# A change to a kernel

A Trainium2 kernel in raw Bass. Each change is traced through the code before it is run; then its result is given, and at the end why.

## The inputs

From the reference program:

~~~python
kernel_name = 'mk_seq_postln_d2_jaxref_r8_3fba18'
~~~

The reference program's inputs, by name, type and shape:

~~~text
L0_attn_x: float32 [16, 512, 128]
L0_attn_miu_x: float32 [1, 1, 128]
L0_attn_lambda_: float32 [5, 1, 1, 128]
L0_attn_A_lora: float32 [128, 160]
L0_attn_B_lora: float32 [5, 32, 128]
L0_attn_td_miu: float32 [1, 1, 128]
L0_attn_td_A: float32 [128, 64]
L0_attn_td_B: float32 [64, 128]
L0_attn_u: float32 [2, 64]
L0_attn_Wr: float32 [128, 128]
L0_attn_Wk: float32 [128, 128]
L0_attn_Wv: float32 [128, 128]
L0_attn_Wg: float32 [128, 128]
L0_attn_Wo: float32 [128, 128]
L0_attn_gn_gamma: float32 [128]
L0_attn_gn_beta: float32 [128]
L0_ffn_Wv: float32 [128, 128]
L0_ffn_bv: float32 [128]
L0_ffn_Wg: float32 [8, 128]
L0_ffn_bg: float32 [8]
L0_ffn_Wp: float32 [8, 8, 128]
L0_ffn_alpha: float32 []
L0_ffn_g_r: float32 [8]
L0_ffn_b_r: float32 [8]
L0_ffn_g_c: float32 [8]
L0_ffn_b_c: float32 [8]
L0_ffn_W1: float32 [8, 32, 128]
L0_ffn_b1: float32 [8, 32]
L0_ffn_W2: float32 [8, 128, 32]
L0_ffn_b2: float32 [8, 128]
L1_attn_W_z: float32 [128, 128]
L1_attn_b_z: float32 [128]
L1_attn_W_h: float32 [128, 128]
L1_attn_b_h: float32 [128]
L1_ffn_Wr: float32 [128, 8]
L1_ffn_br: float32 [8]
L1_ffn_W1: float32 [8, 128, 512]
L1_ffn_b1: float32 [8, 512]
L1_ffn_W2: float32 [8, 512, 128]
L1_ffn_b2: float32 [8, 128]
~~~

## The kernel

This version passes the check below. Parts that the changes do not touch are left out, as marked.

~~~python
from contextlib import ExitStack
import concourse.bass as bass
from concourse import mybir
ALU = mybir.AluOpType
ACT = mybir.ActivationFunctionType
F32 = mybir.dt.float32
U32 = mybir.dt.uint32
AX_X = mybir.AxisListType.X
P = 128
T = 512
B = 16
SUB = T // P
HEADS, HS = 2, 64
RANK = 32
MIXES = 5
TD = 64
E0, INNER, PROTO = 8, 32, 8
E1, HID = 8, 512
CAP = B * T * 2 // E1
SLOTS = E1 * CAP
LEVELS = 6
TILE = 512
EPS = 1e-5
BIG = 1.0e30
FIELDS = [
# ... lines 26 to 35 left out
WIDTH = sum(w for _, w in FIELDS)
KT = HID // P
EXPERT_WIDTH = 2 * HID + KT + P
def build_network(nc, x_t, params, masks, experts, out):
    with ExitStack() as ctx:
        def sb(name, shape, dt=F32):
            return ctx.enter_context(nc.sbuf_tensor(name, shape, dt))
        def sems(text):
            return {n: ctx.enter_context(nc.semaphore(n)) for n in text.split()}
        slots_in = nc.dram_tensor("slots_in", [SLOTS, P], F32, kind="Internal").ap()
        slots_out = nc.dram_tensor("slots_out", [SLOTS, P], F32, kind="Internal").ap()
        rows = nc.dram_tensor("rows_after_gru", [B, P, SUB, P], F32, kind="Internal").ap()
# ... lines 48 to 52 left out
        def p(name, lo=0, hi=None, parts=P):
            start, w = col[name]
            return par[0:parts, start + lo:start + (w if hi is None else hi)]
# ... lines 56 to 140 left out
            def __init__(self, tag):
                self.best = sb(tag + "best", [P, 2, SUB])
                self.equal = sb(tag + "equal", [P, SUB, E0])
                self.rank = sb(tag + "rank", [P, SUB])
                self.hot = sb(tag + "hot", [P, 2, SUB, E0])
                self.rest = sb(tag + "rest", [P, SUB, E0])
                self.gap = sb(tag + "gap", [P, SUB])
                self.ratio = sb(tag + "ratio", [P, SUB])
                self.den = sb(tag + "den", [P, SUB])
                self.share = sb(tag + "share", [P, SUB, 2])
        ffn_top, gru_top = Top2("ffn_"), Top2("gru_")
        bank = {n: ctx.enter_context(nc.psum_tensor(n, [P, T], F32))
                for n in ("mix0", "mix1", "ffn0", "ffn1", "gru0", "gru1")}
        wkv_banks = ctx.enter_context(nc.psum_tensor("wkv_banks", [P, 2 * T], F32))
# ... lines 155 to 175 left out
        def w1_of(s, m):
            return expert_par[:, s, m * P:(m + 1) * P]
        def w2_of(s, k):
            return expert_par[:, s, HID + k * P:HID + (k + 1) * P]
        def b1_of(s, m):
            return expert_par[:, s, 2 * HID + m:2 * HID + m + 1]
        def b2_of(s):
            return expert_par[:, s, 2 * HID + KT:2 * HID + KT + P]
# ... lines 184 to 202 left out
        def past(eng, signal, value):
            if not (isinstance(value, int) and value <= 0):
                eng.wait_ge(signal, value)
        def turns(eng, count, turn, peeled=1):
            for n in range(peeled):
                turn(n, n == 0, False)
            with eng.Fori(peeled, count - 1) as n:
                turn(n, False, False)
            turn(count - 1, False, True)
        def experts_sp(sp):
            def weights(e, s):
                sp.dma_start(expert_par[:, s, :], experts[e]).then_inc(w_loaded[s], 16)
            def load(g, b):
                sp.dma_start(tile_in[:, b, :, :], slot_tiles_in[g]).then_inc(slots_loaded[b], 16)
# ... lines 217 to 238 left out
            def transpose_tile(g, b):
                past(pe, sem["slot_t_ready"], g - 1)
                pe.wait_ge(slots_loaded[b], (g - b) * 8 + 16)
                for r in range(SUB):
                    last = pe.transpose(turn_banks[b][:, r * P:(r + 1) * P], tile_in[:, b, r, :], p("ident"))
                last.then_inc(sem["slot_t_ps"], 1)
# ... lines 245 to 269 left out
        def experts_act(act):
            def turn(pair, first, final):
                for u in range(tiles_turn):
                    g, b, s = pair * tiles_turn + u, u % 2, u // tiles_per
                    for m in range(KT):
                        act.wait_ge(sem["up_ps"], g * KT + m + 1)
                        if m == 0:
                            past(act, sem["down_ps"], g - 1)
                        nc.scalar.activation(act_h[:, b, m, :], up_banks[m][:, :], ACT.Gelu, bias=b1_of(s, m)).then_inc(sem["act_ready"], 1)
            act.wait_ge(w_loaded[0], 16)
            act.wait_ge(w_loaded[1], 16)
            turns(act, E1 // 2, turn)
        def experts_dve(dve):
            def take_tile(g, b):
                dve.wait_ge(sem["slot_t_ps"], g + 1)
                past(dve, sem["up_ps"], (g - 1) * KT)
                nc.vector.tensor_copy(tile_t[:, b, :], turn_banks[b][:, :]).then_inc(sem["slot_t_ready"], 1)
            take_tile(0, 0)
            def turn(pair, first, final):
                for u in range(tiles_turn):
                    g, b, s = pair * tiles_turn + u, u % 2, u // tiles_per
                    if not (final and u == tiles_turn - 1):
                        take_tile(g + 1, 1 - b)
                    dve.wait_ge(sem["down_ps"], g + 1)
                    past(dve, exp_stored[b], (g - b) * 8)
                    b2 = b2_of(s).unsqueeze(1).to_broadcast([P, SUB, P])
                    nc.vector.tensor_tensor(tile_out[:, b, :, :], down_banks[b][:, :].rearrange("p (r c) -> p r c", r=SUB), b2,
                                            ALU.add).then_inc(sem["exp_out_ready"], 1)
# ... lines 298 to 300 left out
            def turn(pair, first, final):
                for s in range(2):
                    row = pair * 2 + s
                    past(sp, sem["y_out_ready"], row - 1)
                    sp.dma_start(y_rows[:, s, :, :], rows[row]).then_inc(rows_loaded[s], 16)
                    if not (first and s == 0):
                        store(row - 1, 1 - s)
            def store(row, s):
                sp.wait_ge(sem["y_out_ready"], row + 1)
                sp.dma_start(out[row].rearrange("(c p) n -> p c n", p=P), y_out[:, s, :, :]).then_inc(out_stored[s], 16)
# ... lines 311 to 315 left out
            def gather(row, s):
                past(pool, sem["comb_ready"], row - 1)
                pool.wait_ge(sem["pick_ready"], row + 1)
                pool.sem_inc(sem["pool_passed"], 1)
                for n in range(2 * SUB):
                    nc.gpsimd.indirect_dma_start(
                        got[:, s, n, :], None, slots_out, bass.IndirectOffsetOnAxis(ap=pick[:, s, n:n + 1], axis=0),
                        bounds_check=SLOTS - 1, oob_is_err=False).then_inc(gathered[s], 16)
# ... lines 324 to 327 left out
            def turn(pair, first, final):
                for s in range(2):
                    row = pair * 2 + s
                    pool.wait_ge(sem["last_var_ready"], row + 1)
                    nc.gpsimd.tensor_tensor(last_rstd[:, s, :], last_var[:, s, :], powers[:, 0, 0:SUB], ALU.pow).then_inc(sem["last_rstd_ready"], 1)
                    if not final:
                        gather(row + 2, s)
# ... lines 335 to 337 left out
            def take_picks(row, s):
                if isinstance(row, int):
                    at = slice(row * SUB * 2, (row + 1) * SUB * 2)
                else:
                    at = bass.ds(row * (SUB * 2), SUB * 2)
                v.tensor_copy(pick_gate[:, s, :], gate_all[:, at])
                v.tensor_copy(pick[:, s, :], slot_all[:, at]).then_inc(sem["pick_ready"], 1)
# ... lines 345 to 367 left out
            def normalise(row, s, pair):
                dve.wait_ge(sem["last_rstd_ready"], row + 1)
                past(dve, out_stored[s], pair * 16)
                for c in range(SUB):
                    ins = v.tensor_scalar(y_out[:, s, c, :], y_rows[:, s, c, :], mean_var[:, s, c, 0:1], last_rstd[:, s, c:c + 1],
                                          ALU.subtract, ALU.mult)
                ins.then_inc(sem["y_out_ready"], 1)
            take_picks(0, 0)
            take_picks(1, 1)
            def turn(pair, first, final):
                for s in range(2):
                    row = pair * 2 + s
                    combine(row, s, pair)
                    if not final:
                        take_picks(row + 2, s)
                    if s == 1:
                        normalise(row - 1, 0, pair)
                    elif not first:
                        normalise(row - 1, 1, pair - 1)
# ... lines 387 to 389 left out
        ROUTER_STEPS = 27
        ROUTE_STEPS = 30
        LIVE = [(0, (1, 0, 0, 0)), (1, (1, 1, 0, 0)), (2, (1, 1, 1, 0)), (3, (1, 1, 1, 1)), None,
                (B, (0, 1, 1, 1)), (B + 1, (0, 0, 1, 1)), (B + 2, (0, 0, 0, 1))]
        STEPS = 17
        def pipeline(eng, stages):
            def turn(i, live):
                for step in range(STEPS):
                    for lag in range(4):
                        if live[lag]:
                            stages[lag](step, i - lag)
            for entry in LIVE:
                if entry is None:
                    with eng.Fori(4, B) as i:
                        turn(i, (1, 1, 1, 1))
                else:
                    turn(*entry)
        @block.sync
        def _(sp):
            sp.dma_start(par[:, :], params).then_inc(sem["params_in"], 16)
            sp.dma_start(mask[:, :, :], masks).then_inc(sem["masks_in"], 16)
            sp.wait_ge(sem["cleared"], 1)
            zero_src = zeros[:, :]
            zero_dst = slots_in.rearrange("(n p r) c -> n p (r c)", p=P, r=16)
            for n in range(SLOTS // (P * 16)):
                sp.dma_start(zero_dst[n], zero_src).then_inc(sem["zeroed_slots"], 16)
            def mix(step, j):
                if step == 0:
                    sp.wait_ge(sem["mixed_ready"], MIXES * j)
                    sp.dma_start(x_in[:, 1:T + 1], x_t[j]).then_inc(sem["x_in_loaded"], 16)
            def wkv(step, j):
                if step == 1:
                    sp.wait_ge(sem["o_ps"], j)
                    sp.dma_start(x_res[:, :], x_t[j]).then_inc(sem["x_res_loaded"], 16)
            def ffn(step, j):
                pass
            def gru(step, j):
                if step == 8:
                    sp.wait_ge(sem["rows_ready"], j + 1)
                    sp.dma_start(rows[j], x3_rows[:, :, :]).then_inc(sem["rows_stored"], 16)
            pipeline(sp, (mix, wkv, ffn, gru))
            experts_sp(sp)
            last_sp(sp)
        @block.tensor
        def _(pe):
            mm = pe.matmul
            def columns(ps, width, src, rhs):
                for c in range(SUB):
                    last = mm(ps[:, c * width:(c + 1) * width], src[:, c * P:(c + 1) * P], rhs, start=True, stop=True)
                return last
            def broadcast(ps, stat, width):
                w = P // width
                for c in range(SUB):
                    for h in range(width):
                        lhs = stat[:, c * width + h:c * width + h + 1].to_broadcast([P, w])
                        last = mm(ps[h * w:(h + 1) * w, c * P:(c + 1) * P], lhs, p("ident"), start=True, stop=True)
                return last
            pe.wait_ge(sem["params_in"], 16)
            mm(mix0[:, 0:P], p("wo"), p("centre"), start=True, stop=True)
            mm(mix0[:, P:2 * P], p("fv_raw"), p("centre"), start=True, stop=False)
            mm(mix0[:, P:2 * P], p("ident"), p("centre"), start=False, stop=True)
            for n in range(2):
                mm(mix0[:, (2 + n) * P:(3 + n) * P], p("f_w2", n * P, (n + 1) * P), p("centre"), start=True, stop=True)
            mm(mix1[0:E0, 0:P], p("f_b2"), p("centre"), start=True, stop=True)
            mm(mix1[:, P:P + 1], p("centre"), p("f_bv"), start=True, stop=True).then_inc(sem["setup_pe"], 1)
            def mix(step, j):
                if step == 2:
                    pe.wait_ge(sem["gate_ready"], j)
                    pe.wait_ge(sem["value_ready"], 3 * j)
                    pe.wait_ge(sem["x_mixed_ready"], j + 1)
                    mm(mix0[:, :], p("lora_a", 0, P), x_mixed[:, :], start=True, stop=True)
                    mm(mix1[0:RANK, :], p("lora_a", P), x_mixed[:, :], start=True, stop=True).then_inc(sem["lora_ps"], 1)
                if 3 <= step <= 7:
                    f = step - 3
                    ps = (mix0, mix1)[f % 2]
                    if f == 0:
                        pe.wait_ge(sem["lora_ready"], 2 * j + 2)
                    if f >= 2:
                        pe.wait_ge(sem["mixed_part"], MIXES * j + f - 1)
                    if f < 4:
                        lhs, rhs = p("lora_b")[f * RANK:(f + 1) * RANK], lora[f * RANK:(f + 1) * RANK, :]
                    else:
                        lhs, rhs = p("lora_b4", parts=RANK), lora4[:, :]
                    mm(ps[:, :], lhs, rhs, start=True, stop=True).then_inc(sem["miu_ps"], 1)
                if step == 8:
                    pe.wait_ge(sem["mixed_part"], MIXES * j + 5)
                    pe.wait_ge(sem["mixed_ready"], MIXES * j + 1)
                    mm(mix0[0:TD, :], p("td_a"), mixed[:, 0, :], start=True, stop=True).then_inc(sem["td_ps"], 1)
                if step == 9:
                    pe.wait_ge(sem["td_ready"], j + 1)
                    mm(mix0[:, :], p("td_b", parts=TD), td_hid[:, :], start=True, stop=True).then_inc(sem["w_ps"], 1)
                    pe.wait_ge(sem["mixed_ready"], MIXES * j + 2)
                    mm(mix1[:, :], p("wk"), mixed[:, 1, :], start=True, stop=True).then_inc(sem["k_ps"], 1)
                if step == 11:
                    pe.wait_ge(sem["exp_w_ready"], j + 1)
                    pe.wait_ge(sem["mixed_ready"], MIXES * j + 4)
                    mm(mix0[:, :], p("wr"), mixed[:, 3, :], start=True, stop=True).then_inc(sem["r_ps"], 1)
                if step == 13:
                    pe.wait_ge(sem["key_ready"], j + 1)
                    for c in range(SUB):
                        last = mm(mix1[:, c * P:(c + 1) * P], mixed[:, 2, c * P:(c + 1) * P], p("wv"), start=True, stop=True)
                    last.then_inc(sem["v_ps"], 1)
                if step == 14:
                    pe.wait_ge(sem["recep_ready"], 2 * j + 2)
                    pe.wait_ge(sem["mixed_ready"], MIXES * j + 5)
                    mm(mix0[:, :], p("wg"), mixed[:, 4, :], start=True, stop=True).then_inc(sem["g_ps"], 1)
            def wkv(step, j):
                if step <= LEVELS:
                    right = recep_u if step == 0 else recep
                    if step == 0:
                        pe.wait_ge(sem["key_ready"], j + 1)
                        pe.wait_ge(sem["recep_ready"], 2 * j + 2)
                        pe.wait_ge(sem["x1_ready"], j)
                    elif step == 1:
                        pe.wait_ge(sem["att_copied"], (LEVELS + 1) * j + 1)
                    else:
                        pe.wait_ge(sem["att_copied"], (LEVELS + 1) * j + step)
                        pe.wait_ge(sem["level_scaled"], (LEVELS + 1) * j + step - 1)
                    pe.sem_inc(sem["pe_passed"], 1)
                    for c in range(SUB):
                        for h in range(HEADS):
                            for q in range(2):
                                tok = slice(c * P + q * 64, c * P + q * 64 + 64)
                                last = mm(by_head[q * 64:q * 64 + 64, h, c, :], key[h * 64:h * 64 + 64, tok],
                                          right[h * 64:h * 64 + 64, tok], start=True, stop=True)
                    last.then_inc(sem["level_ps"], 1)
                if step == 7:
                    pe.wait_ge(sem["att_copied"], (LEVELS + 1) * (j + 1))
                    pe.wait_ge(sem["level_scaled"], (LEVELS + 1) * j + LEVELS)
                    pe.sem_inc(sem["pe_passed"], 1)
                    for c in range(SUB):
                        for h in range(HEADS):
                            last = mm(by_head[0:64, h, c, :], key[h * 64:h * 64 + 64, c * P:c * P + 64],
                                      recep[h * 64:h * 64 + 64, c * P + 64:c * P + P], start=True, stop=True)
                    last.then_inc(sem["off_ps"], 1)
                if step == 8:
                    pe.wait_ge(sem["off_ready"], j + 1)
                    pe.wait_ge(sem["level_scaled"], (LEVELS + 1) * (j + 1))
                    for c in range(SUB - 1):
                        last = pe.transpose(wkv0[:, c * P:(c + 1) * P], key[:, c * P:(c + 1) * P], p("ident"))
                    last.then_inc(sem["key_t_ps"], 1)
                    pe.wait_ge(sem["value_ready"], 3 * j + 3)
                    for c in range(SUB):
                        for h in range(HEADS):
                            lane = slice(h * 64, h * 64 + 64)
                            first, second = slice(c * P, c * P + 64), slice(c * P + 64, c * P + P)
                            mm(wkv1[lane, first], value_lo[:, c, lane], att[:, h, c, :], start=(c == 0), stop=False, skip_group_check=True)
                            mm(wkv1[lane, second], value_hi[:, c, lane], att[:, h, c, :], start=False, stop=False, skip_group_check=True)
                            last = mm(wkv1[lane, second], value_lo[:, c, lane], att_off[:, h, c, :], start=False, stop=(c == 0),
                                      skip_group_check=True)
                    last.then_inc(sem["intra_ps"], 1)
                if step == 9:
                    pe.wait_ge(sem["key_rows_ready"], j + 1)
                    for c in range(SUB - 1):
                        last = mm(wkv0[:, c * P:(c + 1) * P], key_rows[:, c, :], value[:, c, :], start=True, stop=True)
                    last.then_inc(sem["kv_ps"], 1)
                if step == 10:
                    pe.wait_ge(sem["state_ready"], j + 1)
                    for c in range(1, SUB):
                        last = mm(wkv1[:, c * P:(c + 1) * P], state[:, c - 1, :], recep[:, c * P:(c + 1) * P],
                                  start=False, stop=True, skip_group_check=True)
                    last.then_inc(sem["y_ps"], 1)
                if step == 11:
                    pe.wait_ge(sem["y_ready"], j + 1)
                    mm(wkv0[:, :], p("group_centre"), y_sb[:, :], start=True, stop=True).then_inc(sem["gn_cen_ps"], 1)
                if step == 12:
                    pe.wait_ge(sem["gn_sq_ready"], j + 1)
                    columns(wkv1, HEADS, wkv_sq, p("group_var")).then_inc(sem["gn_var_ps"], 1)
                if step == 13:
                    pe.wait_ge(sem["gn_cen_ready"], j + 1)
                    pe.wait_ge(sem["gn_rstd_ready"], j + 1)
                    broadcast(wkv0, gn_rstd, HEADS).then_inc(sem["gn_bc_ps"], 1)
                if step == 14:
                    pe.wait_ge(sem["x_res_loaded"], 16 * (j + 1))
                    pe.wait_ge(sem["gated_ready"], j + 1)
                    mm(wkv0[:, :], p("centre"), x_res[:, :], start=True, stop=False)
                    mm(wkv0[:, :], c_wo, gated[:, :], start=False, stop=True).then_inc(sem["o_ps"], 1)
                if step == 15:
                    pe.wait_ge(sem["ln1_sq_ready"], j + 1)
                    columns(wkv1, 1, wkv_sq, p("mean_col", 0, 1)).then_inc(sem["ln1_var_ps"], 1)
                if step == 16:
                    pe.wait_ge(sem["ln1_cen_ready"], j + 1)
                    pe.wait_ge(sem["ln1_rstd_ready"], j + 1)
                    broadcast(wkv0, ln1_rstd, 1).then_inc(sem["ln1_bc_ps"], 1)
            def ffn(step, j):
                if step == 0:
                    pe.wait_ge(sem["x2_ready"], j)
                    pe.wait_ge(sem["x1_ready"], j + 1)
                    mm(ffn0[:, :], p("fv"), x1[:, :], start=True, stop=True).then_inc(sem["val_ps"], 1)
                if step == 1:
                    pe.wait_ge(sem["val_ready"], j + 1)
                    w = E0 * (1 + PROTO)
                    columns(ffn1, w, val, p("f_router")).then_inc(sem["router_ps"], 1)
                if step in (3, 5):
                    n = (step - 3) // 2
                    if n == 1:
                        pe.wait_ge(sem["h_read"], 4 * j + 2)
                    mm(ffn0[:, :], p("f_w1", n * P, (n + 1) * P), val[:, :], start=True, stop=True).then_inc(sem["h_ps"], 1)
                if step == 8:
                    pe.wait_ge(sem["expert_w_ready"], j + 1)
                    for c in range(SUB):
                        last = pe.transpose(ffn1[0:E0, c * P:(c + 1) * P], expert_w[:, c, :], p("ident"))
                    last.then_inc(sem["wt_ps"], 1)
                if step == 9:
                    pe.wait_ge(sem["h_read"], 4 * j + 4)
                    pe.wait_ge(sem["wt_ready"], j + 1)
                    for n, ps in enumerate((ffn0, ffn1)):
                        mm(ps[:, :], p("spread", n * P, (n + 1) * P, parts=E0), expert_wt[:, :],
                           start=True, stop=True).then_inc(sem["spread_ps"], 1)
                if step == 11:
                    pe.wait_ge(sem["hid_ready"], 2 * j + 2)
                    mm(ffn0[:, :], c_fv, x1[:, :], start=True, stop=False)
                    mm(ffn0[:, :], c_b2[:, :], expert_wt[:, :], start=False, stop=False)
                    mm(ffn0[:, :], c_w2[0], hid[:, 0, :], start=False, stop=False)
                    mm(ffn0[:, :], c_w2[1], hid[:, 1, :], start=False, stop=True).then_inc(sem["delta_ps"], 1)
                if step == 12:
                    pe.wait_ge(sem["ln2_sq_ready"], j + 1)
                    columns(ffn1, 1, ffn_sq, p("mean_col", 0, 1)).then_inc(sem["ln2_var_ps"], 1)
                if step == 13:
                    pe.wait_ge(sem["ln2_cen_ready"], j + 1)
                    pe.wait_ge(sem["ln2_rstd_ready"], j + 1)
                    broadcast(ffn0, ln2_rstd, 1).then_inc(sem["ln2_bc_ps"], 1)
            def gru(step, j):
                if step == 0:
                    pe.wait_ge(sem["rows_ready"], j)
                    pe.wait_ge(sem["slots_ready"], j)
                    pe.wait_ge(sem["x2_ready"], j + 1)
                    mm(gru0[:, :], p("wz"), x2[:, :], start=True, stop=True).then_inc(sem["z_ps"], 1)
                    mm(gru1[:, :], p("wh"), x2[:, :], start=True, stop=True).then_inc(sem["t_ps"], 1)
                if step == 3:
                    pe.wait_ge(sem["z_read"], j + 1)
                    pe.wait_ge(sem["hidden_ready"], j + 1)
                    mm(gru0[:, :], p("centre"), x2[:, :], start=True, stop=False)
                    mm(gru0[:, :], c_quarter, hidden[:, :], start=False, stop=True).then_inc(sem["g_out_ps"], 1)
                if step == 4:
                    pe.wait_ge(sem["t_read"], 2 * j + 2)
                    pe.wait_ge(sem["ln3_sq_ready"], j + 1)
                    columns(gru1, 1, gru_sq, p("mean_col", 0, 1)).then_inc(sem["ln3_var_ps"], 1)
                if step == 5:
                    pe.wait_ge(sem["ln3_cen_ready"], j + 1)
                    pe.wait_ge(sem["ln3_rstd_ready"], j + 1)
                    broadcast(gru0, ln3_rstd, 1).then_inc(sem["ln3_bc_ps"], 1)
                if step == 6:
                    pe.wait_ge(sem["x3_ready"], j + 1)
                    columns(gru1, E1, x3, p("e_router")).then_inc(sem["logits_ps"], 1)
                    for c in range(SUB):
                        last = pe.transpose(gru0[:, c * P:(c + 1) * P], x3[:, c * P:(c + 1) * P], p("ident"))
                    last.then_inc(sem["rows_ps"], 1)
                if step == 12:
                    pe.wait_ge(sem["chosen_ready"], j + 1)
                    mm(gru1[:, 0:SUB * E1], p("upper"), chosen[:, :, :].rearrange("p c e -> p (c e)"), start=True, stop=False)
                    mm(gru1[:, 0:SUB * E1], p("ones"), seen[:, 0:SUB, :].rearrange("p c e -> p (c e)"),
                       start=False, stop=True).then_inc(sem["rank_ps"], 1)
            pipeline(pe, (mix, wkv, ffn, gru))
            experts_pe(pe)
        @block.scalar
        def _(act):
            def f(out, in_, func, **kw):
                return nc.scalar.activation(out, in_, func, **kw)
            act.wait_ge(sem["params_in"], 16)
            f(sig_alpha, p("alpha"), ACT.Tanh, scale=0.5).then_inc(sem["alpha_tanh"], 1)
            def mix(step, j):
                if step == 2:
                    act.wait_ge(sem["lora_ps"], j + 1)
                    f(lora[:, :], mix0[:, :], ACT.Tanh).then_inc(sem["lora_ready"], 1)
                    f(lora4[:, :], mix1[0:RANK, :], ACT.Tanh).then_inc(sem["lora_ready"], 1)
                if step == 8:
                    act.wait_ge(sem["td_ps"], j + 1)
                    f(td_hid[:, :], mix0[0:TD, :], ACT.Tanh).then_inc(sem["td_ready"], 1)
                if step == 10:
                    act.wait_ge(sem["w_ps"], j + 1)
                    f(exp_w[:, :], mix0[:, :], ACT.Exp, bias=p("td_miu")).then_inc(sem["exp_w_ready"], 1)
                    act.wait_ge(sem["exp_w_ready"], j + 1)
                    act.wait_ge(sem["level_scaled"], (LEVELS + 1) * j)
                    f(decay[:, :], exp_w[:, :], ACT.Exp, scale=-1.0).then_inc(sem["decay_ready"], 1)
                if step == 12:
                    act.wait_ge(sem["k_ps"], j + 1)
                    act.wait_ge(sem["y_ps"], j)
                    f(key[:, :], mix1[:, :], ACT.Copy).then_inc(sem["key_ready"], 1)
                    act.wait_ge(sem["r_ps"], j + 1)
                    f(recep[:, :], mix0[:, :], ACT.Copy).then_inc(sem["recep_ready"], 1)
                    f(recep_u[:, :], mix0[:, :], ACT.Identity, scale=p("bonus")).then_inc(sem["recep_ready"], 1)
                if step == 14:
                    act.wait_ge(sem["v_ps"], j + 1)
                    for dst, lane in ((value, slice(0, P)), (value_lo, slice(0, 64)), (value_hi, slice(64, P))):
                        f(dst[lane, :, :].rearrange("p c n -> p (c n)"), mix1[lane, :], ACT.Copy).then_inc(sem["value_ready"], 1)
                if step == 15:
                    act.wait_ge(sem["g_ps"], j + 1)
                    f(tanh_g[:, :], mix0[:, :], ACT.Tanh, scale=0.5).then_inc(sem["tanh_g_ready"], 1)
            def wkv(step, j):
                if step == 7:
                    act.wait_ge(sem["off_ps"], j + 1)
                    f(att_off[0:64, :, :, :], by_head[0:64], ACT.Copy).then_inc(sem["off_ready"], 1)
                if step == 8:
                    act.wait_ge(sem["key_t_ps"], j + 1)
                    f(key_rows[:, :, :].rearrange("p c n -> p (c n)"), wkv0[:, 0:(SUB - 1) * P], ACT.Copy).then_inc(sem["key_rows_ready"], 1)
                if step == 10:
                    act.wait_ge(sem["y_ps"], j + 1)
                    f(y_sb[:, :], wkv1[:, :], ACT.Copy).then_inc(sem["y_ready"], 1)
                if step == 11:
                    act.wait_ge(sem["gn_cen_ps"], j + 1)
                    f(wkv_sq[:, :], wkv0[:, :], ACT.Square).then_inc(sem["gn_sq_ready"], 1)
                    f(wkv_cen[:, :], wkv0[:, :], ACT.Copy).then_inc(sem["gn_cen_ready"], 1)
                if step == 14:
                    act.wait_ge(sem["o_ps"], j + 1)
                    f(wkv_sq[:, :], wkv0[:, :], ACT.Square).then_inc(sem["ln1_sq_ready"], 1)
                    f(wkv_cen[:, :], wkv0[:, :], ACT.Copy).then_inc(sem["ln1_cen_ready"], 1)
            def ffn(step, j):
                if step == 0:
                    act.wait_ge(sem["val_ps"], j + 1)
                    f(val[:, :], ffn0[:, :], ACT.Identity, bias=p("f_bv")).then_inc(sem["val_ready"], 1)
                if step == 1:
                    act.wait_ge(sem["router_step"], ROUTER_STEPS * j + 1)
                    routed = ffn1[:, 0:SUB * E0 * (1 + PROTO)].rearrange("p (c w) -> p c w", c=SUB)
                    f(proto_sq[:, :, :], routed[:, :, E0:], ACT.Square).then_inc(sem["proto_sq_ready"], 1)
                if step in (4, 6):
                    n = (step - 4) // 2
                    act.wait_ge(sem["h_ps"], 2 * j + n + 1)
                    f(tanh_h[:, n, :], ffn0[:, :], ACT.Tanh, scale=0.5, bias=half_b1[:, n:n + 1]).then_inc(sem["h_read"], 1)
                    f(half_h[:, n, :], ffn0[:, :], ACT.Identity, scale=0.5, bias=half_b1[:, n:n + 1]).then_inc(sem["h_read"], 1)
                if step == 7:
                    act.wait_ge(sem["ffn_gap_ready"], j + 1)
                    f(ffn_top.ratio[:, :], ffn_top.gap[:, :], ACT.Exp).then_inc(sem["ffn_ratio_ready"], 1)
                if step == 8:
                    act.wait_ge(sem["wt_ps"], j + 1)
                    f(expert_wt[:, :], ffn1[0:E0, :], ACT.Copy).then_inc(sem["wt_ready"], 1)
                if step == 11:
                    act.wait_ge(sem["delta_ps"], j + 1)
                    f(ffn_sq[:, :], ffn0[:, :], ACT.Square, bias=c_bv).then_inc(sem["ln2_sq_ready"], 1)
                    f(ffn_cen[:, :], ffn0[:, :], ACT.Identity, bias=c_bv).then_inc(sem["ln2_cen_ready"], 1)
            def gru(step, j):
                if step == 0:
                    act.wait_ge(sem["z_ps"], j + 1)
                    f(tanh_z[:, :], gru0[:, :], ACT.Tanh, scale=0.5, bias=half_bz).then_inc(sem["z_read"], 1)
                    act.wait_ge(sem["t_ps"], j + 1)
                    f(tanh_t[:, :], gru1[:, :], ACT.Tanh, scale=0.5, bias=half_bh).then_inc(sem["t_read"], 1)
                    f(lin_t[:, :], gru1[:, :], ACT.Identity, scale=2.0, bias=double_bh).then_inc(sem["t_read"], 1)
                if step == 3:
                    act.wait_ge(sem["g_out_ps"], j + 1)
                    f(gru_sq[:, :], gru0[:, :], ACT.Square).then_inc(sem["ln3_sq_ready"], 1)
                    f(gru_cen[:, :], gru0[:, :], ACT.Copy).then_inc(sem["ln3_cen_ready"], 1)
                if step == 6:
                    act.wait_ge(sem["rows_ps"], j + 1)
                    act.wait_ge(sem["scattered"], 16 * 2 * SUB * j)
                    act.wait_ge(sem["rows_stored"], 16 * j)
                    f(x3_rows[:, :, :].rearrange("p c n -> p (c n)"), gru0[:, :], ACT.Copy).then_inc(sem["rows_ready"], 1)
                if step == 11:
                    act.wait_ge(sem["gru_gap_ready"], j + 1)
                    f(gru_top.ratio[:, :], gru_top.gap[:, :], ACT.Exp).then_inc(sem["gru_ratio_ready"], 1)
            act.wait_ge(sem["setup_done"], 1)
            pipeline(act, (mix, wkv, ffn, gru))
            experts_act(act)
        def top2_pick(link, s, top):
            desc = p("descend").rearrange("p (c e) -> p c e", c=SUB)
            for n, src in ((0, s), (1, top.rest[:, :, :])):
                link(nc.vector.tensor_reduce(top.best[:, n, :], src, AX_X, ALU.max))
                link(nc.vector.tensor_tensor(top.equal[:, :, :], src, top.best[:, n, :].unsqueeze(2).to_broadcast([P, SUB, E0]), ALU.is_equal))
                link(nc.vector.tensor_tensor(top.equal[:, :, :], top.equal[:, :, :], desc, ALU.mult))
                link(nc.vector.tensor_reduce(top.rank[:, :], top.equal[:, :, :], AX_X, ALU.max))
                link(nc.vector.tensor_tensor(top.hot[:, n, :, :], desc, top.rank[:, :].unsqueeze(2).to_broadcast([P, SUB, E0]), ALU.is_equal))
                if n == 0:
                    link(nc.vector.scalar_tensor_tensor(top.rest[:, :, :], top.hot[:, 0, :, :], -BIG, s, ALU.mult, ALU.add))
        @block.vector
        def _(dve):
            v = nc.vector
            tt, ts, stt = v.tensor_tensor, v.tensor_scalar, v.scalar_tensor_tensor
            def linker(signal, base):
                count = [0]
                def link(ins):
                    count[0] += 1
                    ins.then_inc(signal, 1)
                    dve.wait_ge(signal, base + count[0])
                return link, count
            setup, _ = linker(sem["setup_dve"], 0)
            v.memset(zeros[:, :], 0.0).then_inc(sem["cleared"], 1)
            setup(v.memset(x_in[:, 0:1], 0.0))
            setup(v.memset(att[:, :, :, :], 0.0))
            setup(v.memset(att_off[:, :, :, :], 0.0))
            setup(v.memset(value_lo[:, :, :], 0.0))
            setup(v.memset(value_hi[:, :, :], 0.0))
            setup(v.memset(state[:, :, :], 0.0))
            setup(v.memset(seen[:, :, :], 0.0))
            setup(v.memset(powers[:, 0, :], -0.5))
            setup(v.memset(powers[:, 1, :], 0.5))
            dve.wait_ge(sem["params_in"], 16)
            setup(ts(half_beta, p("gn_beta"), 0.5, None, ALU.mult))
            setup(ts(half_b1, p("f_b1"), 0.5, None, ALU.mult))
            setup(ts(half_bz, p("b_z"), 0.5, None, ALU.mult))
            setup(ts(half_bh, p("b_h"), 0.5, None, ALU.mult))
            setup(ts(double_bh, p("b_h"), 2.0, None, ALU.mult))
            setup(ts(c_quarter, p("centre"), 0.25, None, ALU.mult))
            dve.wait_ge(sem["alpha_tanh"], 1)
# ... lines 782 to 938 left out
            def shares(link, top):
                link(ts(top.den[:, :], top.ratio[:, :], 1.0, None, ALU.add))
                link(v.reciprocal(top.share[:, :, 0], top.den[:, :]))
                link(tt(top.share[:, :, 1], top.ratio[:, :], top.share[:, :, 0], ALU.mult))
            def gru(step, j):
                if step == 1:
                    link, _ = linker(sem["gru_step"], 4 * j)
                    dve.wait_ge(sem["t_read"], 2 * j + 2)
                    dve.wait_ge(sem["z_read"], j + 1)
                    link(tt(lin_t[:, :], lin_t[:, :], tanh_t[:, :], ALU.max))
                    link(ts(keep_z[:, :], tanh_z[:, :], -0.5, 0.5, ALU.mult, ALU.add))
                    link(ts(take_z[:, :], tanh_z[:, :], 1.0, None, ALU.add))
                    link(stt(take_z[:, :], lin_t[:, :], 1.0, take_z[:, :], ALU.add, ALU.mult))
                if step == 2:
                    dve.wait_ge(sem["gru_step"], 4 * j + 4)
                    v.tensor_tensor_scan(hidden[:, :], keep_z[:, :], take_z[:, :], 0.0, ALU.mult, ALU.add).then_inc(sem["hidden_ready"], 1)
                if step == 4:
                    dve.wait_ge(sem["ln3_var_ps"], j + 1)
                    ts(ln3_var[:, :], gru1[:, 0:SUB], EPS, None, ALU.add).then_inc(sem["ln3_var_ready"], 1)
                if step == 5:
                    dve.wait_ge(sem["ln3_bc_ps"], j + 1)
                    tt(x3[:, :], gru_cen[:, :], gru0[:, :], ALU.mult).then_inc(sem["x3_ready"], 1)
                if step == 7:
                    link, _ = linker(sem["route_step"], j * ROUTE_STEPS)
                    dve.wait_ge(sem["logits_ps"], j + 1)
                    br = p("e_br").unsqueeze(1).to_broadcast([P, SUB, E1])
                    link(tt(logits[:, :, :], gru1[:, 0:SUB * E1].rearrange("p (c e) -> p c e", c=SUB), br, ALU.add))
                    top2_pick(link, logits[:, :, :], gru_top)
                    tt(gru_top.gap[:, :], gru_top.best[:, 1, :], gru_top.best[:, 0, :], ALU.subtract).then_inc(sem["gru_gap_ready"], 1)
                    link(tt(chosen[:, :, :], gru_top.hot[:, 0, :, :], gru_top.hot[:, 1, :, :], ALU.add))
                    link(v.tensor_copy(seen[:, 0, :], seen[:, SUB, :]))
                    for c in range(SUB):
                        ins = tt(seen[:, c + 1, :], seen[:, c, :], chosen[:, c, :], ALU.add)
                        if c < SUB - 1:
                            link(ins)
                    ins.then_inc(sem["chosen_ready"], 1)
                if step == 13:
                    link, _ = linker(sem["route_step"], j * ROUTE_STEPS + 17)
                    dve.wait_ge(sem["gru_ratio_ready"], j + 1)
                    shares(link, gru_top)
                    dve.wait_ge(sem["rank_ps"], j + 1)
                    rank = gru1[:, 0:SUB * E1].rearrange("p (c e) -> p c e", c=SUB)
                    link(ts(over[:, :, :], rank, float(CAP), float(SLOTS), ALU.is_ge, ALU.mult))
                    link(tt(slot_of[:, :, :], rank, p("slot_base").rearrange("p (c e) -> p c e", c=SUB), ALU.add))
                    link(tt(slot_of[:, :, :], slot_of[:, :, :], over[:, :, :], ALU.max))
                    for n in range(2):
                        link(tt(pick_tmp[:, :, n, :], slot_of[:, :, :], gru_top.hot[:, n, :, :], ALU.mult))
                    link(v.tensor_reduce(slot_f[:, :, :], pick_tmp[:, :, :, :], AX_X, ALU.add))
                    dve.wait_ge(sem["scattered"], 16 * 2 * SUB * j)
                    link(v.tensor_copy(slot_scatter[:, :], slot_f[:, :, :].rearrange("p c n -> p (c n)")))
                    link(ts(kept[:, :, :], slot_f[:, :, :], float(SLOTS), None, ALU.is_lt))
                    link(tt(slot_f[:, :, :], slot_f[:, :, :], kept[:, :, :], ALU.mult))
                    row = slice(j * SUB * 2, j * SUB * 2 + SUB * 2) if isinstance(j, int) else bass.ds(j * (SUB * 2), SUB * 2)
                    link(v.tensor_copy(slot_all[:, row], slot_f[:, :, :].rearrange("p c n -> p (c n)")))
                    tt(gate_all[:, row], gru_top.share[:, :, :].rearrange("p c n -> p (c n)"),
                       kept[:, :, :].rearrange("p c n -> p (c n)"), ALU.mult).then_inc(sem["slots_ready"], 1)
            pipeline(dve, (mix, wkv, ffn, gru))
            experts_dve(dve)
            last_dve(dve)
        @block.gpsimd
        def _(pool):
            g = nc.gpsimd
            pool.wait_ge(sem["setup_done"], 1)
            pool.wait_ge(sem["zeroed_slots"], 16 * (SLOTS // (P * 16)))
            def power(out, in_, which, n):
                return g.tensor_tensor(out, in_, powers[:, which, 0:n], ALU.pow)
            def mix(step, j):
                if 4 <= step <= 8:
                    f = step - 4
                    pool.wait_ge(sem["mixed_part"], MIXES * j + f + 1)
                    g.tensor_tensor(mixed[:, f, :], mixed[:, f, :], x_in[:, 1:T + 1], ALU.add).then_inc(sem["mixed_ready"], 1)
            def wkv(step, j):
                if step == 12:
                    pool.wait_ge(sem["gn_var_ready"], j + 1)
                    power(gn_rstd[:, :], gn_var[:, :], 0, SUB * HEADS).then_inc(sem["gn_rstd_ready"], 1)
                if step == 15:
                    pool.wait_ge(sem["ln1_var_ready"], j + 1)
                    power(ln1_rstd[:, :], ln1_var[:, :], 0, SUB).then_inc(sem["ln1_rstd_ready"], 1)
            def ffn(step, j):
                if step == 2:
                    pool.wait_ge(sem["norm_sq_ready"], j + 1)
                    power(rc[:, 1, :, :].rearrange("p c e -> p (c e)"), rc_sq[:, 1, :, :].rearrange("p c e -> p (c e)"), 1,
                          SUB * E0).then_inc(sem["norm_ready"], 1)
                if step == 4:
                    pool.wait_ge(sem["rc_sq_ready"], j + 1)
                    power(rc_rstd[:, :], rc_sum[:, :], 0, 2 * SUB).then_inc(sem["rc_rstd_ready"], 1)
                if step == 12:
                    pool.wait_ge(sem["ln2_var_ready"], j + 1)
                    power(ln2_rstd[:, :], ln2_var[:, :], 0, SUB).then_inc(sem["ln2_rstd_ready"], 1)
            def gru(step, j):
                if step == 4:
                    pool.wait_ge(sem["ln3_var_ready"], j + 1)
                    power(ln3_rstd[:, :], ln3_var[:, :], 0, SUB).then_inc(sem["ln3_rstd_ready"], 1)
                if step == 14:
                    pool.wait_ge(sem["slots_ready"], j + 1)
                    pool.wait_ge(sem["rows_ready"], j + 1)
                    pool.sem_inc(sem["pool_passed"], 1)
                    for c in range(SUB):
                        for n in range(2):
                            g.indirect_dma_start(
                                slots_in, bass.IndirectOffsetOnAxis(ap=slot_scatter[:, 2 * c + n:2 * c + n + 1], axis=0),
                                x3_rows[:, c, :], None, bounds_check=SLOTS - 1, oob_is_err=False).then_inc(sem["scattered"], 16)
            pipeline(pool, (mix, wkv, ffn, gru))
            last_pool(pool)
def pack_params(a):
    import numpy as np
    def put(rows, width):
        full = np.zeros((P, width), np.float32)
        full[:rows.shape[0]] = rows
        return full
    def column(x):
        return np.asarray(x).reshape(-1, P).T
    def row(x):
        return np.broadcast_to(np.asarray(x).reshape(1, -1), (P, np.asarray(x).size))
    eye = np.eye(P, dtype=np.float32)
    head = np.arange(P) // HS
    same = (head[:, None] == head[None, :]).astype(np.float32)
    before = (np.arange(P)[:, None] < np.arange(P)[None, :]).astype(np.float32)
    group_var = (head[:, None] == np.arange(HEADS)[None, :]).astype(np.float32) * (4.0 / HS)
    spread = (np.arange(E0)[:, None] == (np.arange(2 * P) // INNER)[None, :]).astype(np.float32)
    lora_b = np.asarray(a["L0_attn_B_lora"])
    fields = {
        "ident": eye, "centre": (eye - 1.0 / P).astype(np.float32), "group_centre": (eye - same / HS).astype(np.float32),
        "upper": before, "ones": np.ones((P, P), np.float32), "mean_col": np.full((P, 2), 1.0 / P, np.float32),
        "group_var": group_var, "spread": put(spread, 2 * P),
        "descend": row(np.tile(np.arange(E0, 0, -1), SUB).astype(np.float32)),
        "slot_base": row(np.tile(np.arange(E1) * CAP, SUB).astype(np.float32)),
        "lora_a": a["L0_attn_A_lora"], "lora_b": lora_b[0:4].reshape(P, P), "lora_b4": put(lora_b[4], P),
        "td_a": a["L0_attn_td_A"], "td_b": put(np.asarray(a["L0_attn_td_B"]), P),
        "wk": np.asarray(a["L0_attn_Wk"]).T, "wv": np.asarray(a["L0_attn_Wv"]).T, "wr": np.asarray(a["L0_attn_Wr"]).T,
        "wg": np.asarray(a["L0_attn_Wg"]).T, "wo": a["L0_attn_Wo"],
        "fv": np.asarray(a["L0_ffn_Wv"]).T, "fv_raw": a["L0_ffn_Wv"],
        "f_router": np.concatenate([np.asarray(a["L0_ffn_Wg"]), np.asarray(a["L0_ffn_Wp"]).reshape(E0 * PROTO, P)]).T,
        "f_w1": np.asarray(a["L0_ffn_W1"]).reshape(2 * P, P).T,
        "f_w2": np.asarray(a["L0_ffn_W2"]).transpose(1, 0, 2).reshape(P, 2 * P), "f_b2": np.asarray(a["L0_ffn_b2"]).T,
        "wz": np.asarray(a["L1_attn_W_z"]).T, "wh": np.asarray(a["L1_attn_W_h"]).T, "e_router": a["L1_ffn_Wr"],
        "miu_x": column(a["L0_attn_miu_x"]), "lam": column(a["L0_attn_lambda_"]), "td_miu": column(a["L0_attn_td_miu"]),
        "bonus": column(a["L0_attn_u"]), "gn_gamma": column(a["L0_attn_gn_gamma"]), "gn_beta": column(a["L0_attn_gn_beta"]),
        "f_bv": column(a["L0_ffn_bv"]), "f_b1": column(a["L0_ffn_b1"]), "b_z": column(a["L1_attn_b_z"]), "b_h": column(a["L1_attn_b_h"]),
        "f_bg": row(a["L0_ffn_bg"]), "f_gr": row(a["L0_ffn_g_r"]), "f_br": row(a["L0_ffn_b_r"]), "f_gc": row(a["L0_ffn_g_c"]),
        "f_bc": row(a["L0_ffn_b_c"]), "alpha": row(a["L0_ffn_alpha"]), "e_br": row(a["L1_ffn_br"]),
    }
    for name, width in FIELDS:
        assert np.asarray(fields[name]).shape == (P, width), name
    return np.ascontiguousarray(np.concatenate([np.asarray(fields[name]) for name, _ in FIELDS], axis=1))
def pack_experts(a):
    import numpy as np
    w1 = np.asarray(a["L1_ffn_W1"])
    w2 = np.asarray(a["L1_ffn_W2"]).reshape(E1, KT, P, P).transpose(0, 2, 1, 3).reshape(E1, P, HID)
    b1 = np.asarray(a["L1_ffn_b1"]).reshape(E1, KT, P).transpose(0, 2, 1)
    b2 = np.broadcast_to(np.asarray(a["L1_ffn_b2"])[:, None, :], (E1, P, P))
    return np.ascontiguousarray(np.concatenate([w1, w2, b1, b2], axis=2))
def level_masks():
    import numpy as np
    src = (np.arange(P) % 64)[:, None]
    dst = np.arange(64)[None, :]
    found = [src == dst]
    for level in range(LEVELS):
        b = 1 << level
        found.append((src // (2 * b) == dst // (2 * b)) & (src % (2 * b) < b) & (dst % (2 * b) >= b))
    return np.ascontiguousarray(np.stack(found, axis=1).astype(np.uint32))
def kernel(**inputs):
    import numpy as np
    import concourse.bacc as bacc
    from concourse.bass_utils import run_bass_kernel_spmd as run
    nc = bacc.Bacc("TRN2", target_bir_lowering=False, num_devices=1)
    arrays = {
        "x_t": np.ascontiguousarray(np.asarray(inputs["L0_attn_x"]).transpose(0, 2, 1)),
        "params": pack_params(inputs),
        "masks": level_masks(),
        "experts": pack_experts(inputs),
    }
    args = [nc.dram_tensor(n, a.shape, mybir.dt.from_np(a.dtype), kind="ExternalInput").ap() for n, a in arrays.items()]
    args.append(nc.dram_tensor("out_0_dram", (B, T, P), F32, kind="ExternalOutput").ap())
    build_network(nc, *args)
    r = run(nc, [arrays], core_ids=[0])
    return r.results[0]["out_0_dram"]
~~~

## The check

Each version is built for the chip and then run in the instruction-level simulator with its race detector on. The run must end, and the outputs must be finite and agree with the reference within bounds. A version can fail by a data race, a semaphore race, a deadlock, NaN or inf, wrong values, a read of memory that it has not written, or a refusal by the build. The simulator fills memory that was never written with NaN and refuses most reads of bytes that still belong to an earlier tile.

## Change 1, to the kernel above

~~~diff
--- before.py
+++ after.py
@@ -489,7 +489,7 @@
                     for c in range(SUB):
                         last = mm(mix1[:, c * P:(c + 1) * P], mixed[:, 2, c * P:(c + 1) * P], p("wv"), start=True, stop=True)
                     last.then_inc(sem["v_ps"], 1)
-                if step == 14:
+                if step == 16:
                     pe.wait_ge(sem["recep_ready"], 2 * j + 2)
                     pe.wait_ge(sem["mixed_ready"], MIXES * j + 5)
                     mm(mix0[:, :], p("wg"), mixed[:, 4, :], start=True, stop=True).then_inc(sem["g_ps"], 1)
@@ -559,7 +559,7 @@
                     pe.wait_ge(sem["gn_cen_ready"], j + 1)
                     pe.wait_ge(sem["gn_rstd_ready"], j + 1)
                     broadcast(wkv0, gn_rstd, HEADS).then_inc(sem["gn_bc_ps"], 1)
-                if step == 14:
+                if step == 16:
                     pe.wait_ge(sem["x_res_loaded"], 16 * (j + 1))
                     pe.wait_ge(sem["gated_ready"], j + 1)
                     mm(wkv0[:, :], p("centre"), x_res[:, :], start=True, stop=False)
@@ -669,7 +669,7 @@
                     act.wait_ge(sem["r_ps"], j + 1)
                     f(recep[:, :], mix0[:, :], ACT.Copy).then_inc(sem["recep_ready"], 1)
                     f(recep_u[:, :], mix0[:, :], ACT.Identity, scale=p("bonus")).then_inc(sem["recep_ready"], 1)
-                if step == 14:
+                if step == 16:
                     act.wait_ge(sem["v_ps"], j + 1)
                     for dst, lane in ((value, slice(0, P)), (value_lo, slice(0, 64)), (value_hi, slice(64, P))):
                         f(dst[lane, :, :].rearrange("p c n -> p (c n)"), mix1[lane, :], ACT.Copy).then_inc(sem["value_ready"], 1)
@@ -690,7 +690,7 @@
                     act.wait_ge(sem["gn_cen_ps"], j + 1)
                     f(wkv_sq[:, :], wkv0[:, :], ACT.Square).then_inc(sem["gn_sq_ready"], 1)
                     f(wkv_cen[:, :], wkv0[:, :], ACT.Copy).then_inc(sem["gn_cen_ready"], 1)
-                if step == 14:
+                if step == 16:
                     act.wait_ge(sem["o_ps"], j + 1)
                     f(wkv_sq[:, :], wkv0[:, :], ACT.Square).then_inc(sem["ln1_sq_ready"], 1)
                     f(wkv_cen[:, :], wkv0[:, :], ACT.Copy).then_inc(sem["ln1_cen_ready"], 1)
@@ -1029,7 +1029,7 @@
                 if step == 4:
                     pool.wait_ge(sem["ln3_var_ready"], j + 1)
                     power(ln3_rstd[:, :], ln3_var[:, :], 0, SUB).then_inc(sem["ln3_rstd_ready"], 1)
-                if step == 14:
+                if step == 16:
                     pool.wait_ge(sem["slots_ready"], j + 1)
                     pool.wait_ge(sem["rows_ready"], j + 1)
                     pool.sem_inc(sem["pool_passed"], 1)
~~~

### Trace

1. Hunks in order.
 - Hunk 1: PE `mix`, the `wg` product into `mix0` with `g_ps`, goes from step 14 to 16.
 - Hunk 2: PE `wkv`, the pair of products into `wkv0` with `o_ps`, goes from 14 to 16.
 - Hunk 3: ACT `mix`, the three copies out of `mix1` with `value_ready`, goes from 14 to 16.
 - Hunk 4: ACT `wkv`, `wkv_sq` and `wkv_cen` out of `wkv0` with `ln1_sq_ready` and `ln1_cen_ready`, goes from 14 to 16.
 - Hunk 5: Pool `gru`, the scatters with `pool_passed` and `scattered`, goes from 14 to 16.
 No shape, operand or buffer changes; only queue positions do.

2. What a step number means. `pipeline` runs `for step in range(STEPS)` with `STEPS = 17`, then `for lag in range(4)`, calling `stages[lag](step, i - lag)`. Step 16 is therefore still emitted; nothing is dropped. Each engine's stream follows steps, then lags. A wait at step 15 stands in its engine's stream ahead of all step 16 instructions of that turn.

3. Hunk 1, turn 0 (`(0, (1, 0, 0, 0))`, j=0). Can the later `g_ps` block anything? ACT step 15 does `act.wait_ge(sem["g_ps"], j + 1)`, so it waits for 1. PE has only `mix` live, has no `mix` work at step 15, and reaches step 16. There it waits for `recep_ready` 2, given by ACT step 12, and `mixed_ready` 5, given by Pool steps 4 to 8. `g_ps` reaches 1 and ACT goes on. Turn 0 closes on these lines.

4. Hunk 3, turn 0. ACT step 16 waits `v_ps` 1, which PE sends at step 13, and writes `value`, `value_lo`, `value_hi`; `value_ready` becomes 3. Could turn 1 overwrite `mix1` too early? PE step 2 at j=1 waits `pe.wait_ge(sem["value_ready"], 3 * j)`, that is 3, before `mix1[0:RANK, :]`. PE `wkv` step 8 at j=0 waits for `3 * j + 3` = 3 before reading the values. Both hold with the copies at step 16.

5. Hunks 2 and 4, turn 1 (`(1, (1, 1, 0, 0))`, `wkv` j=0). The consumer on PE was not moved: `if step == 15:` does `pe.wait_ge(sem["ln1_sq_ready"], j + 1)`, so it waits for 1, then `columns(wkv1, 1, wkv_sq, ...)`. Who brings `ln1_sq_ready` to 1? The ACT line `f(wkv_sq[:, :], wkv0[:, :], ACT.Square).then_inc(sem["ln1_sq_ready"], 1)`, now at step 16, after `act.wait_ge(sem["o_ps"], j + 1)`, which waits for 1. Who brings `o_ps` to 1? The PE line `mm(wkv0[:, :], c_wo, gated[:, :], start=False, stop=True).then_inc(sem["o_ps"], 1)`, now at step 16 of turn 1, behind the step 15 wait in PE's own stream.

6. Does an earlier increment satisfy that wait? In turn 0 the `wkv` lag is not live, so neither semaphore moves. The value at PE's step 15 is 0 against a threshold of 1. Could PE pass the wait and issue the later products first? The Trainium skill's TensorE page limits reordering on PE to pulling LDWEIGHTS ahead, with MATMULs in program order; the step 16 matmuls stay behind the blocked wait. The cycle is PE step 15 on `ln1_sq_ready`, ACT step 16 on `o_ps`, PE step 16 behind PE step 15.

7. A second cycle stands beside it. ACT `mix` step 15 at j=1 waits `g_ps` 2, which PE gives at step 16 of turn 1, behind the same blocked step 15. ACT does not even reach the `ln1_sq_ready` line. Pool `wkv` step 15 waits `ln1_var_ready`; its increment is in lines left out, and no guess is needed, since PE never issues the matmul giving `ln1_var_ps`.

8. Hunk 5. Would the scatter at step 16 hurt by itself? It waits `slots_ready` and `rows_ready` at j+1, given by DVE step 13 and ACT step 6 of the same turn. The next turn's ACT step 6 and DVE step 13 wait `16 * 2 * SUB * j` on `scattered`, which guards `x3_rows` and `slot_scatter`. This order is sound. The `gru` lag first becomes live in turn 3, which is never reached.

9. Could a race come before the stall? In turn 0 and the start of turn 1, `mix0` is rewritten only after `gate_ready`, and `mix1` after `value_ready`. `wkv0` in turn 1 holds the `gn_bc_ps` broadcast of step 13, and the next writer sits at step 16. The moved instructions that do run keep their waits. Lines of DVE `mix` and `wkv` are left out; the printed lines show no unordered access up to the stall.

10. Weighing. The one fault found is certain on every schedule: PE's step 15 wait for `ln1_sq_ready` precedes the `o_ps` products that it needs, from the first `wkv` trip. Forecast: the kernel stalls in turn 1, with PE, ACT and then the other engines waiting for ever.

Verdict before the run: it deadlocks (chance of passing: 2 in 100).

### Result

The version deadlocked.

~~~text
DeadlockException: Deadlock detected!
simulate(): machine quiescent with 45 timeline(s) still parked — deadlock:
  core 0 I-3001: parked on SemWait { wait: SyncWait { sync_type: semaphore, id: 130, ant_name: Some("g_ps"), wait_mode: sem_ge_imm, wait_value: Some(2), wait_reg: None }, receive_overhead_ns: 8 }
  core 0 I-3797: parked on SemWait { wait: SyncWait { sync_type: semaphore, id: 131, ant_name: Some("tanh_g_ready"), wait_mode: sem_ge_imm, wait_value: Some(2), wait_reg: None }, receive_overhead_ns: 11 }
  core 0 I-5731: parked on SemWait { wait: SyncWait { sync_type: semaphore, id: 160, ant_name: Some("ln1_var_ready"), wait_mode: sem_ge_imm, wait_value: Some(1), wait_reg: None }, receive_overhead_ns: 35 }
[cut]
~~~

## Trying a fix

Step 5 found this cycle. The printed `ln1_var_ready` wait for 1 is its Pool end. The `g_ps` and `tanh_g_ready` waits for 2 are step 7's branch. `ln1_sq_ready` must precede PE step 15. Returning only PE fails: ACT step 15 awaits `g_ps` first. Both `wkv` hunks return to 14.

~~~diff
--- before.py
+++ after.py
@@ -560,5 +560,5 @@
                     pe.wait_ge(sem["gn_rstd_ready"], j + 1)
                     broadcast(wkv0, gn_rstd, HEADS).then_inc(sem["gn_bc_ps"], 1)
-                if step == 16:
+                if step == 14:
                     pe.wait_ge(sem["x_res_loaded"], 16 * (j + 1))
                     pe.wait_ge(sem["gated_ready"], j + 1)
@@ -691,5 +691,5 @@
                     f(wkv_sq[:, :], wkv0[:, :], ACT.Square).then_inc(sem["gn_sq_ready"], 1)
                     f(wkv_cen[:, :], wkv0[:, :], ACT.Copy).then_inc(sem["gn_cen_ready"], 1)
-                if step == 16:
+                if step == 14:
                     act.wait_ge(sem["o_ps"], j + 1)
                     f(wkv_sq[:, :], wkv0[:, :], ACT.Square).then_inc(sem["ln1_sq_ready"], 1)
~~~

`o_ps` and `ln1_sq_ready` now come before PE step 15, so PE reaches step 16 and sends `g_ps`, which frees ACT step 15. The `value_ready` copies and the scatters stay at 16, ahead of their next-turn consumers. The remaining risk is a left-out DVE line that needs `value_ready` or `tanh_g_ready` before `gated_ready`. The latter would already have stalled the original, because ACT waits for `o_ps` before `g_ps`, so that risk is small. Chance of passing: 94 in 100.

The patched version passed the check.

The run confirms that both `wkv` hunks at step 14 remove the stall while hunks 1, 3 and 5 stay at 16; the patched version was not run on a chip. The patch cures the cycle and gives up hunks 2 and 4. Neither hunk was tested alone. The cause calls the `ln1_var_ready` wait the cycle's "Pool end"; a Pool wait there stands downstream, outside the cycle. It also names step 5's cycle, but the printed `g_ps` wait for 2 shows ACT held at step 15, before its moved `o_ps` wait. The cycle that closed is therefore the one of step 7: PE step 15 waits for `ln1_sq_ready`, whose line stands behind ACT's `g_ps` wait, and `g_ps` stands behind PE step 15. The forecast's doubt rested on left-out DVE lines.

## Why change 1 failed

The rule comes from the code: a wait blocks everything behind it in its engine's stream, so a producer must not stand behind a wait that needs its own increment. Before the change, the `o_ps` products and the Square that gives `ln1_sq_ready` stood at step 14, ahead of PE's step 15 wait. By the code a chip would hang too: by the Trainium skill's TensorE page, PE only pulls LDWEIGHTS ahead and keeps MATMULs in order. A chip was not run.

The trace in hindsight. The forecast was right, and steps 5 and 7 decided it.

Step 9 is false where it says "In turn 0 and the start of turn 1, `mix0` is rewritten only after `gate_ready`, and `mix1` after `value_ready`". In turn 0 those waits ask for 0; inside a turn `mix0` is rewritten after `lora_ready`, `mixed_part` and `exp_w_ready`, among others, and `mix1` at step 13 after `key_ready`. The finding does not depend on it. Step 9 also leaned on left-out DVE lines.

The patched version still has Pool's scatter at step 16, so step 8's reading is borne out for the check. It also keeps `g_ps` and the `value_ready` copies there. The second cycle of step 7 is gone all the same, because the `ln1_sq_ready` line now stands ahead of ACT's step 15 wait.

To carry over. When a producer is moved later within an in-order engine stream, list every wait between its old and new place on that engine, and follow each through the other engines to see whether it needs the moved instruction.
